# A change to a kernel

A Trainium2 kernel in raw Bass. Each change is traced through the code before it is run; then its result is given, and at the end why.

## The inputs

From the reference program:

~~~python
kernel_name = 'mk_vit_tower_d1_tok_img256_r4_ccaee5'
~~~

The reference program's inputs, by name, type and shape:

~~~text
x: float32 [4, 64, 56, 56]
L0_tok_w1: float32 [192, 64]
L0_tok_b1: float32 [192]
L0_tok_w2: float32 [64, 64]
L0_tok_b2: float32 [64]
L0_tok_pos_emb: float32 [7, 7]
L0_attn_Wq: float32 [64, 64]
L0_attn_Wk: float32 [64, 64]
L0_attn_Wv: float32 [64, 64]
L0_ffn_Wr: float32 [64, 8]
L0_ffn_br: float32 [8]
L0_ffn_W1: float32 [8, 64, 128]
L0_ffn_b1: float32 [8, 128]
L0_ffn_W2: float32 [8, 128, 64]
L0_ffn_b2: float32 [8, 64]
L0_ffn_gamma: float32 [64]
L0_ffn_beta: float32 [64]
~~~

## The kernel

This version passes the check below. Parts that the changes do not touch are left out, as marked.

~~~python
import math
import numpy as np
import concourse.bass as bass
from concourse import mybir
from contextlib import ExitStack
F32 = mybir.dt.float32
F16 = mybir.dt.float16
BF16 = mybir.dt.bfloat16
I32 = mybir.dt.int32
LOW = F16
ALU = mybir.AluOpType
ACT = mybir.ActivationFunctionType
AX = mybir.AxisListType
B, C, HT = 4, 64, 56
WS, NH = 4, 8
WT = WS * WS
NTOK = HT * HT
NW = HT // WS
NPAIR = NW * NW // 2
TILES = -(-NTOK // 128)
UT = 5
UPB = TILES // UT
UNITS = B * UPB
UP = UT * 4
UC = UP * WT
UTOK = UT * 128
HF = UTOK // 2
NE, NF = 8, 128
EPS = 1e-5
RW = HT + 2
RAWW = 6 + HT * RW + 2
KC = 448
NKC = NTOK // KC
CAPACITY = float(math.ceil(B * NTOK * 1.25 / NE))
HEAD_ROWS = 20
C_ID, C_REP, C_HEAD, C_PAR, C_WIN, C_EDGE = 0, 128, 384, 392, 408, 410
C_RANK = C_EDGE + TILES * WT
C_DIAG = C_RANK + NE
C_END = C_DIAG + B
# ... lines 40 to 67 left out
W_END = 722
def vit_tower(nc, x, wts, Wq, Wk, Wv, Wr, br, W1, b1_t, W2, fb2, gamma, beta, cst, out, tok):
    ctx = ExitStack()
    with ctx:
        def sb(name, shape, dt=F32):
            return ctx.enter_context(nc.sbuf_tensor(name, shape, dt))
        def sem(name):
            return ctx.enter_context(nc.semaphore(name))
        bank = [ctx.enter_context(nc.psum_tensor(f"bank{i}", [128, 512], F32)) for i in range(8)]
        xw = sb("xw", [128, UNITS * UC])
        x3 = xw[:, :].rearrange("p (t c) -> p t c", c=C)
        h = sb("h", [128, B * TILES, C])
        xv = sb("xv", [128, B * TILES, C])
        xt = sb("xt", [128, B * TILES * 128], F16)
        cs = sb("cs", [128, C_END])
# ... lines 83 to 95 left out
        at = [0]
        def cut(n, dt=F32):
            words = n if dt in (F32, I32) else -(-n // 2)
            a = scr[:, at[0]:at[0] + words]
            at[0] += words
            assert at[0] <= 22300, at[0]
            return a if dt == F32 else a.bitcast(dt)
        raw = [cut(RAWW) for _ in range(2)]
        xu = [cut(384) for _ in range(2)]
        qb = [cut(UP * 32).rearrange("p (n q) -> p n q", q=32) for _ in range(2)]
        km = cut(UP * 128).rearrange("p (n h k) -> p n h k", h=NH, k=WT)
        v2 = cut(384)
        rs = cut(768)
        kk = cut(UC)
        vb = [cut(8 * 3 * 2 * C).rearrange("p (n c) -> p n c", c=C) for _ in range(2)]
        s1 = cut(UTOK)
        mx, den, rden = (cut(UT * NH) for _ in range(3))
        pn = cut(UTOK)
        pts = cut(UTOK)
        o = cut(6 * C)
        ots = cut(384)
        xnu = cut(UTOK, F16).rearrange("p (t c) -> p t c", c=128)
        ln_s = sb("ln_s", [128, 8 * UT])
        ln_c = sb("ln_c", [128, UT * C])
        ln_q = sb("ln_q", [128, UT * C])
        at[0] = 0
        NP = 6
        VLAG = 4
        TAIL = 2
        LEAD = 30
        p32 = [cut(UTOK) for _ in range(NP)]
        qh = [cut(UTOK, F16) for _ in range(3)]
        ql = [cut(UTOK, F16) for _ in range(3)]
        un = cut(UTOK)
        att = cut(UT * C)
        rd = cut(UT)
        mxk = [cut(UT * NKC).rearrange("p (t k) -> p t k", k=NKC) for _ in range(2)]
        mq = cut(UT)
        zm = cut(UT * C, F16).rearrange("p (t c) -> p t c", c=C)
        xt3 = [cut(384) for _ in range(2)]
        hs = [[cut(UTOK) for _ in range(2)] for _ in range(2)]
        y1 = cut(UT * C)
        yo = [cut(UT * C).rearrange("p (t c) -> p t c", c=C) for _ in range(2)]
        y2 = [cut(UT * C) for _ in range(2)]
        w2f = ln_q[:, 0:C]
        wd = cut(NE * (NF + 2 * C)).rearrange("p (e c) -> p e c", e=NE)
        w1d, w2d = wd[:, :, 0:NF], wd[:, :, NF:NF + 2 * C]
        b1d = cut(NE)
        pick = [cut(128) for _ in range(NE)]
# ... lines 145 to 156 left out
        a3 = sb("a3", [128, 3, 128], BF16)
        wvx = sb("wvx", [128, 66])
        sc = sb("sc", [128, 4])
        wr = sb("wr", [64, NE])
# ... lines 161 to 163 left out
        S = {n: sem(n) for n in (
# ... lines 165 to 240 left out
            def __init__(self, eng, name):
                self.eng, self.sem, self.n = eng, S[name], 0
            def __call__(self, ins, lag=0, meanwhile=None):
                self.n += 1
                ins.then_inc(self.sem, 1)
                if meanwhile:
                    meanwhile()
                if self.n > lag:
                    self.eng.wait_ge(self.sem, self.n - lag)
        def halves(ap):
            return ap.rearrange("p (n q) -> p n q", q=WT)
        def bc(ap, shape):
            return ap.to_broadcast(shape)
        def tk(ap, c=C):
            return ap.rearrange("p (t c) -> p t c", c=c)
        def unit_tiles(u):
            return slice(u * UT, u * UT + UT)
        jobs, njobs, maxima_jobs, shift_job, finish_job = {}, 0, {}, {}, {}
        for g in range(-LEAD, UNITS * TILES):
            jobs[g] = []
            for j in range(UNITS):
                k = g - TILES * j
                for n in range(UT * NKC):
                    if k == 2 - LEAD + n * TILES // (UT * NKC):
                        jobs[g].append(("M", j, n, njobs))
                        njobs += 1
                        maxima_jobs[j] = njobs
            for j in range(UNITS):
                k = g - TILES * j
                if k == TILES + VLAG + 2 and j < UNITS - 1:
                    finish_job[j] = njobs
                    jobs[g].append(("F", j, 0, njobs))
                    njobs += 1
                for kind, first, step in (("T", shift_job, -2), ("Q", {}, -LEAD)):
                    if k == step:
                        first[j] = njobs
                        for hf in range(2):
                            jobs[g].append((kind, j, hf, njobs))
                            njobs += 1
        finish_job[UNITS - 1] = njobs
        SIDES = ((0, 2), (1, 3, 4))
        SIDE_AT = (0, 256)
        def hidden_at(i):
            side = next(z for z in range(2) if i in SIDES[z])
            return SIDE_AT[side] + 128 * SIDES[side].index(i)
        def chosen(n):
            return bank[7 if n == 1 else 1]
        @block.sync
        def _(sp):
            def load_x(b):
                head = HEAD_ROWS if b == 0 else 0
                image = []
                for hf in range(2):
                    off = 4 * (1 - hf)
                    image.append(raw[b % 2][64 * hf:64 * hf + 64, off:off + HT * RW].rearrange("p (r c) -> p r c", c=RW))
                    if head:
                        sp.dma_start(image[hf][:, 0:head, 0:HT], x[b, :, 2:2 + head, :]).then_inc(S["image_head_loaded"], 16)
                for hf, im in enumerate(image):
                    sp.dma_start(im[:, head:HT - 2, 0:HT], x[b, :, 2 + head:HT, :]).then_inc(S[f"image_loaded{b % 2}"], 16)
                    sp.dma_start(im[:, HT - 2:HT, 0:HT], x[b, :, 0:2, :]).then_inc(S[f"image_loaded{b % 2}"], 16)
# ... lines 301 to 319 left out
            def bands(u):
                sp.wait_ge(S[f"tokens_out{u % 2}"], 16 * (u // 2 + 1))
                b, s_ = u // UPB, u % UPB
                for a_ in range(8 * UT * s_ // NW, min(NW, 8 * UT * (s_ + 1) // NW)):
                    dst = out[b].rearrange("(a i b j) c -> a b i (j c)", a=NW, i=WS, b=NW)[a_]
                    src = tok[b].rearrange("(n i j) c -> n i (j c)", i=WS, j=WS)[a_ * NW:(a_ + 1) * NW]
                    sp.dma_start(dst, src).then_inc(S["out_stored"], 16)
# ... lines 327 to 337 left out
        def _(g):
# ... lines 339 to 350 left out
            def wrap(b, r0=0, r1=HT):
                if r1 < HT:
                    g.wait_ge(S["image_head_loaded"], 32)
                else:
                    g.wait_ge(S[f"image_loaded{b % 2}"], 64 * (b // 2 + 1))
                rows = raw[b % 2][64:128, 0:HT * RW].rearrange("p (r c) -> p r c", c=RW)
                ch(g.tensor_copy(rows[:, r0:r1, HT:HT + 2], rows[:, r0:r1, 0:2]))
            def order(b, wi):
                band = raw[b % 2][:, 6 + wi * WS * RW:6 + (wi + 1) * WS * RW].rearrange("p (i c) -> p i c", c=RW)
                src = band[:, :, 0:56].rearrange("p i (m q) -> p m i q", q=8)[:, :, :, 0:4]
                at0 = b * UPB * UC + wi * (NW // 2) * WT
                dst = xw[:, at0:at0 + (NW // 2) * WT].rearrange("p (m i q) -> p m i q", i=WS, q=WS)
                g.tensor_copy(dst, src).then_inc(S["band_ordered"], 1)
                g.wait_ge(S["band_ordered"], NW * b + wi + 1)
            def v_mask(u):
                g.wait_ge(S["repeated_copied"], u + 1)
                if u >= 2:
                    g.wait_ge(S["win_out_ready"], u - 1)
                for q in range(2):
                    r = slice(32 * q, 32 * q + 32)
                    g.tensor_tensor(vb[u % 2][r, :, 16 * q:16 * q + 16], rs[r, :].rearrange("p (n c) -> p n c", c=16),
                                    bc(cs[r, C_PAR:C_PAR + 16].rearrange("p (o c) -> p o c", o=1), [32, 48, 16]), ALU.mult).then_inc(S["values_placed_pool"], 1)
                    g.wait_ge(S["values_placed_pool"], 2 * u + q + 1)
            def s_shift(u):
                g.wait_ge(S["scores_max_ready"], 2 * u + 2)
                s = s1.rearrange("p (n k) -> p n k", k=WT)
                g.tensor_tensor(s, s, bc(mx.rearrange("p (n o) -> p n o", o=1), [128, UT * NH, WT]), ALU.subtract).then_inc(S["scores_shifted"], 1)
                g.wait_ge(S["scores_shifted"], u + 1)
            def p_norm(u):
                g.wait_ge(S["win_exp_ready"], 2 * u + 2)
                g.tensor_tensor(pn.rearrange("p (n k) -> p n k", k=WT), pn.rearrange("p (n k) -> p n k", k=WT),
                                bc(rden.rearrange("p (n o) -> p n o", o=1), [128, UT * NH, WT]), ALU.mult).then_inc(S["win_probs_ready"], 1)
                g.wait_ge(S["win_probs_ready"], u + 1)
            def root(n, stats):
                var, y = (stats[:, k * UT:(k + 1) * UT] for k in (3, 4))
                g.wait_ge(S["variance_ready"], n + 1)
                g.tensor_tensor(y, var, nhalf[:, :], ALU.pow).then_inc(S["root_ready"], 1)
            wrap(0, 0, HEAD_ROWS)
            for wi in range(NW):
# ... lines 390 to 392 left out
                if wi == 5:
                    g.wait_ge(S["win_weights_loaded"], NW1)
                    g.tensor_tensor(bias[:, :, :], cs[:, C_EDGE:C_EDGE + TILES * WT].rearrange("p (t k) -> p t k", k=WT),
                                    bc(posq.rearrange("p (o k) -> p o k", o=1), [128, TILES, WT]), ALU.add).then_inc(S["setup_done"], 1)
                    g.wait_ge(S["setup_done"], 2)
            for u in range(UNITS + 3):
# ... lines 399 to 412 left out
            g.wait_ge(S["product_max_ready"], 1)
            g.partition_all_reduce(sc[:, 1:2], sc[:, 0:1], 128, bass.bass_isa.ReduceOp.max).then_inc(S["product_max_ready"], 1)
            def add_beta(i):
                g.wait_ge(S["expert_input_ready"], i + 1)
                hu = h[:, unit_tiles(i), :]
                ch(g.tensor_tensor(hu, hu, bc(ber[:, :].rearrange("p (o c) -> p o c", o=1), [128, UT, C]), ALU.add))
# ... lines 419 to 426 left out
            def out_rest(u):
                g.wait_ge(S["out_normed"], u + 1)
                y3 = tk(y2[u % 2])
                ch(g.tensor_tensor(y3, y3, bc(gar[:, :].rearrange("p (o c) -> p o c", o=1), [128, UT, C]), ALU.mult))
                if u >= 2:
                    g.wait_ge(S[f"tokens_out{u % 2}"], 16 * (u // 2))
                g.tensor_tensor(yo[u % 2], y3, h[:, unit_tiles(u), :], ALU.add).then_inc(S["out_ready"], 1)
                g.wait_ge(S["out_ready"], u + 1)
            for u in range(UNITS):
                g.wait_ge(S["expert_input_transposed"], u + 1)
                g.wait_ge(S["second_weights_ready"], 2 * (u // UPB) + 2)
                x3u = x3[:, unit_tiles(u), :]
                g.tensor_tensor(x3u, x3u, bc(b2s[:, u // UPB, :].rearrange("p (o c) -> p o c", o=1), [128, UT, C]), ALU.add).then_inc(S["residual_biased"], 1)
                if u >= 1:
                    root(2 * UNITS + u - 1, ln_s3[(u - 1) % 2])
# ... lines 442 to 447 left out
        def _(a):
# ... lines 449 to 453 left out
            def x_copy(u):
                b, s_ = u // UPB, u % UPB
                a.wait_ge(S["band_ordered"], NW * b + min(NW, -(-UP * (s_ + 1) // (NW // 2))))
                if u >= 2:
                    a.wait_ge(S["qkv_ready"], u - 1)
                a.activation(xu[u % 2][:, 0:UC], xw[:, u * UC:(u + 1) * UC], ACT.Copy).then_inc(S["x_copied"], 1)
            a.wait_ge(S["buffers_zeroed"], 1)
            x_copy(0)
            for u in range(UNITS + 4):
                e, f, d, g = u - 1, u - 2, u - 3, u - 4
                if 0 <= d < UNITS:
                    a.wait_ge(S["win_out_transposed"], d + 1)
                    if d >= 1:
                        a.wait_ge(S["projection_ready"], d)
                    a.activation(ots, bank[7][:, 0:384], ACT.Copy).then_inc(S["win_out_t_copied"], 1)
                if 0 <= f < UNITS:
                    a.wait_ge(S["probs_transposed"], f + 1)
                    if f >= 1:
                        a.wait_ge(S["win_out_ready"], f)
                    for i, n in ((0, 512), (1, 128)):
                        a.activation(pts[:, 512 * i:512 * i + n], bank[3 + i][:, 0:n], ACT.Copy).then_inc(S["probs_t_copied"], 1)
                if u < UNITS:
                    a.wait_ge(S["qkv_ready"], u + 1)
                    if u >= 2:
                        a.wait_ge(S["win_scores_ready"], u - 1)
                    for hf in range(2):
                        r = slice(64 * hf, 64 * hf + 64)
                        a.activation(qb[u % 2][r, :, 16 * hf:16 * hf + 16], halves(bank[0][r, 0:UC]), ACT.Identity,
                                     bias=bqs[r, :], scale=float(1 / math.sqrt(C / NH))).then_inc(S["queries_placed"], 1)
# ... lines 483 to 490 left out
                if u < UNITS:
# ... lines 492 to 495 left out
                    for i in range(2):
                        l = a.activation(rs[:, 384 * i:384 * i + 384], bank[3 + i][:, 0:384], ACT.Copy)
                        if i == 0:
                            ch(l)
                        else:
                            l.then_inc(S["repeated_copied"], 1)
                if u < UNITS:
# ... lines 503 to 505 left out
                    for q in range(2, 4):
                        r = slice(32 * q, 32 * q + 32)
                        for par in range(2):
                            c0 = 16 * q + 8 * par
                            a.activation(vb[u % 2][r, :, c0:c0 + 8], rs[r, :].rearrange("p (n c) -> p n c", c=16)[:, :, 8 * par:8 * par + 8], ACT.Copy,
                                         scale=cs[r, C_WIN + par:C_WIN + par + 1]).then_inc(S["values_placed_act"], 1)
                if 0 <= g < UNITS:
                    a.wait_ge(S["tokens_transposed"], g + 1)
                    a.activation(xt[:, g * UTOK:(g + 1) * UTOK], bank[2][:, :].bitcast(F16)[:, 0:UTOK], ACT.Copy).then_inc(S["tokens_t_copied"], 1)
                if u + 1 < UNITS:
                    x_copy(u + 1)
            a.wait_ge(S["product_part_ready"], 3)
            a.wait_ge(S["window_phase_done"], 1)
            def q_high(i, hf, idx):
                if i >= 3 and hf == 0:
                    a.wait_ge(S["energies_ready"], 2 * TILES * (i - 2))
                a.wait_ge(S["job_computed"], idx + 1)
                a.activation(qh[i % 3][:, HF * hf:HF * hf + HF], bank[6 + idx % 2][:, 0:HF], ACT.Copy).then_inc(S["query_high"], 1)
            def unnorm(i):
                a.wait_ge(S["step_added"], (i + 1) * TILES)
                if i >= 1:
                    a.wait_ge(S["job_computed"], finish_job[i - 1] + 1)
                for hf in range(2):
                    a.activation(un[:, HF * hf:HF * hf + HF], bank[4 + hf][:, 0:HF], ACT.Copy).then_inc(S["sums_copied"], 1)
            for g in range(-LEAD, UNITS * TILES):
                for kind, i, n, idx in jobs[g]:
                    if kind == "Q":
                        q_high(i, n, idx)
                if g >= 0:
                    if g % TILES == VLAG and g > TILES:
                        unnorm(g // TILES - 1)
                    if g >= NP:
                        a.wait_ge(S["step_added"], g - NP + 1)
                    for hf in range(2):
                        a.wait_ge(S["energies_ready"], 2 * g + hf + 1)
                        a.activation(p32[g % NP][:, HF * hf:HF * hf + HF], bank[(2 * g + hf) % 4][:, 0:HF], ACT.Exp, scale=sc[:, 1:2]).then_inc(S["exp_ready"], 1)
            unnorm(UNITS - 1)
            def pick_expert(n):
                for e in range(NE):
                    m = n * NE + e
                    if m >= NE:
                        a.wait_ge(S["expert_added"], m - NE + 1)
                    a.activation(pick[e], ident, ACT.Copy, scale=cf[:, m:m + 1]).then_inc(S["diagonal_ready"], 1)
            for j, (src, dst, n) in enumerate(((3, 4, NE), (3, 4, NE), (17, 18, 2))):
                a.wait_ge(S["logits_shifted"], j + 1)
# ... lines 551 to 554 left out
            for u in range(UNITS):
                a.wait_ge(S["expert_input_transposed"], u + 1)
                if u >= 2:
                    a.wait_ge(S["hidden_sums_ready"], 4 * (u - 1))
                a.activation(xt3[u % 2], bank[0][:, 0:384], ACT.Copy).then_inc(S["expert_input_t_copied"], 1)
                if u >= 2:
                    a.wait_ge(S["expert_out_ready"], u - 1)
                if u % UPB == 0:
                    a.wait_ge(S["first_weights_ready"], 2 * (u // UPB) + 2)
                for k in range(2):
                    for side in range(2):
                        n = 2 * k + side
                        a.wait_ge(S["hidden_sums_ready"], 4 * u + n + 1)
                        bk_ = 2 * (u // UPB) + k
                        c0, w = SIDE_AT[side], 128 * len(SIDES[side])
                        a.activation(hs[u % 2][k][:, c0:c0 + w], bank[2 + n][:, 0:w], ACT.Gelu, bias=b1s[:, bk_:bk_ + 1])\
                            .then_inc(S["hidden_ready"], 1)
                if u // UPB + 1 < B and u % UPB in (1, 2):
                    pick_expert(2 * (u // UPB) + 1 + u % UPB)
        @block.tensor
        def _(t):
# ... lines 576 to 579 left out
            for u in range(UNITS + 4):
# ... lines 581 to 604 left out
                if u < UNITS:
# ... lines 606 to 616 left out
                    for j in range(3):
                        l = t.matmul(bank[2][:, 128 * j:128 * j + 128], xu[u % 2][:, 128 * j:128 * j + 128], wvb, start=True, stop=True)
                    l.then_inc(S["qkv_ready"], 1)
                if 0 <= d < UNITS:
                    t.wait_ge(S["win_out_t_copied"], d + 1)
                    for j in range(3):
                        l = t.matmul(bank[7][:, 128 * j:128 * j + 128], ots[:, 128 * j:128 * j + 128], w2b, start=True, stop=True)
                    l.then_inc(S["projection_ready"], 1)
                if u < UNITS:
# ... lines 626 to 630 left out
                    for j in range(8):
                        for q in range(4):
                            l = t.matmul(bank[3 + j // 4][32 * q:32 * q + 32, j % 4 * 96:j % 4 * 96 + 96], cs[:, C_REP + 32 * j:C_REP + 32 * j + 32],
                                         v2.rearrange("p (n c) -> p n c", c=C)[:, :, 16 * q:16 * q + 16], start=True, stop=True)
                    l.then_inc(S["values_repeated"], 1)
                if 0 <= g < UNITS:
# ... lines 637 to 643 left out
                if 0 <= f < UNITS:
# ... lines 645 to 651 left out
                        t.wait_ge(S["win_out_picked"], f)
                    for p in range(UP):
                        tt, q = p // 4, p % 4
                        w0 = (3 * (p % 8) + p // 8) * 2
                        l = t.matmul(bank[tt // 4][32 * q:32 * q + 32, tt % 4 * 128:tt % 4 * 128 + 128],
                                     pts[:, tt * 128 + 32 * q:tt * 128 + 32 * q + 32], vb[f % 2][:, w0:w0 + 2, :], start=True, stop=True)
                    l.then_inc(S["win_out_ready"], 1)
            t.wait_ge(S["glob_weights_centred"], 3)
            t.wait_ge(S["tokens_t_copied"], UNITS)
            t.matmul(bank[2][:, 0:128], wq2[:, :], wk2[:, :], start=True, stop=True).then_inc(S["glob_products_ready"], 1)
            t.transpose(bank[3][:, 0:64], wv2[:, :], cs[0:64, C_ID:C_ID + 64]).then_inc(S["glob_products_ready"], 1)
            t.wait_ge(S["product_part_ready"], 3)
            t.wait_ge(S["window_phase_done"], 1)
            t.wait_ge(S["tokens_t_copied"], UNITS)
            def xslot(idx):
                if idx >= 2:
                    t.wait_ge(S["job_used"], idx - 1)
                return bank[6 + idx % 2]
            def q_proj(i, hf, idx):
                bk_ = xslot(idx)
                c0 = i * UTOK + hf * HF
                for j in range(3):
                    l = t.matmul(bk_[:, 0:HF], a3[:, j, :], xt[:, c0:c0 + HF], start=j == 0, stop=j == 2)
                l.then_inc(S["job_computed"], 1)
            def q_max(i, n, idx):
                tt, kc = n // NKC, n % NKC
                bk_ = xslot(idx)
                c0 = i // UPB * TILES * 128 + kc * KC
                if n == 0:
                    t.wait_ge(S["query_high"], 2 * i + 2)
                t.matmul(bk_[:, 0:KC], qh[i % 3][:, tt * 128:tt * 128 + 128], xt[:, c0:c0 + KC], start=True, stop=True).then_inc(S["job_computed"], 1)
            def max_rows(i, hf, idx):
                t.wait_ge(S["maxima_ready"], i + 1)
                bk_ = xslot(idx)
                for c0 in (0, 128, 256):
                    lo = hf * HF + c0
                    n = min(128, HF - c0)
                    while n > 0:
                        tt, p0 = lo // 128, lo % 128
                        m = min(n, 128 - p0)
                        l = t.matmul(bk_[0:64, lo - hf * HF:lo - hf * HF + m], zm[:, tt, :], id16[:, p0:p0 + m], start=True, stop=True)
                        lo += m
                        n -= m
                l.then_inc(S["job_computed"], 1)
            def finish(i, _, idx):
                t.wait_ge(S["sums_copied"], 2 * i + 2)
                bk_ = xslot(idx)
                for j in range(UT):
                    l = t.matmul(bk_[:, 66 * j:66 * j + 66], un[:, 128 * j:128 * j + 128], wvx[:, :], start=True, stop=True)
                l.then_inc(S["job_computed"], 1)
            def energies(i, k):
                s = i * TILES + k
                if k == 0:
                    t.wait_ge(S["job_used"], shift_job[i] + 2)
                kt = i // UPB * TILES + k
                for hf in range(2):
                    n = 2 * s + hf
                    if n >= 4:
                        t.wait_ge(S["exp_ready"], n - 3)
                    for j, q in enumerate((qh, ql)):
                        l = t.matmul(bank[n % 4][:, 0:HF], xt[:, kt * 128:kt * 128 + 128], q[i % 3][:, HF * hf:HF * hf + HF], start=j == 0, stop=j == 1)
                    l.then_inc(S["energies_ready"], 1)
            def values(s, n):
                i, k = s // TILES, s % TILES
                kt = i // UPB * TILES + k
                if k == 0 and i >= 1:
                    t.wait_ge(S["sums_copied"], 2 * i)
                t.wait_ge(S["exp_ready"], 2 * (s + n))
                for hf in range(2):
                    c = slice(HF * hf, HF * hf + HF)
                    for m in range(n):
                        side = m if n == 2 else hf
                        last = n == 1 or (k == TILES - 3 and side == 1 - hf)
                        l = t.matmul(bank[4 + hf][64 * side:64 * side + 64, 0:HF], xv[:, kt + m, :], p32[(s + m) % NP][:, c], start=k == 0, stop=last)
                        if hf == 1:
                            l.then_inc(S["step_added"], 1)
            serve = {"Q": q_proj, "M": q_max, "T": max_rows, "F": finish}
            for g in range(-LEAD, UNITS * TILES + VLAG):
                if 0 <= g < UNITS * TILES:
                    energies(g // TILES, g % TILES)
                todo = jobs.get(g, [])
                for kind, i, n, idx in todo[:2]:
                    serve[kind](i, n, idx)
                if g >= VLAG:
                    k = (g - VLAG) % TILES
                    if k == TILES - 1:
                        values(g - VLAG, 1)
                    elif k % 2:
                        values(g - VLAG - 1, 2)
                for kind, i, n, idx in todo[2:]:
                    serve[kind](i, n, idx)
            finish(UNITS - 1, 0, finish_job[UNITS - 1])
            t.wait_ge(S["expert_input_ready"], UNITS - 1)
            for b in range(B - 1):
                t.matmul(bank[4][0:64, 384 + b:385 + b], acc3[:, b, :], ones[:, 0:1], start=True, stop=True)
            for i in range(TILES):
                if i == TILES - UT:
                    t.wait_ge(S["expert_input_ready"], UNITS)
                l = t.matmul(bank[4][0:64, 383 + B:384 + B], x3[:, (B - 1) * TILES + i, :], ones[:, 0:1], start=i == 0, stop=i == TILES - 1)
            l.then_inc(S["router_step_tensor"], 1)
            t.wait_ge(S["router_step_vector"], 1)
            t.matmul(bank[6][0:B, 16:16 + NE], acc3t[0:64, :], wr[:, :], start=True, stop=True).then_inc(S["router_step_tensor"], 1)
            t.wait_ge(S["router_step_vector"], 2)
            t.matmul(bank[6][0:B, 32:32 + NE], ones[0:B, 0:B], rt[0:B, 0:NE], start=True, stop=True).then_inc(S["router_step_tensor"], 1)
            t.wait_ge(S["router_step_vector"], 3)
            t.matmul(bank[6][:, 64:64 + 4 * B * NE], ones[0:B, :], cf[0:B, :], start=True, stop=True).then_inc(S["router_step_tensor"], 1)
            def select(n):
                if n >= 2:
                    t.wait_ge(S["second_weights_ready"], n)
                for e in range(NE):
                    m = n * NE + e
                    t.wait_ge(S["diagonal_ready"], m + 1)
                    t.matmul(chosen(n)[:, 0:NF + 2 * C], pick[e], wd[:, e, :], start=e == 0, stop=e == NE - 1).then_inc(S["expert_added"], 1)
            def second(u):
                if u >= 2:
                    t.wait_ge(S["expert_out_read"], u - 1)
                if u % UPB == 0:
                    t.wait_ge(S["second_weights_ready"], 2 * (u // UPB) + 2)
                t.wait_ge(S["hidden_ready"], 4 * u + 4)
                for i in range(UT):
                    for k in range(2):
                        l = t.matmul(bank[6 + u % 2][:, C * i:C * i + C], hs[u % 2][k][:, hidden_at(i):hidden_at(i) + 128],
                                     w2s[:, 2 * (u // UPB) + k, :], start=k == 0, stop=k == 1)
                l.then_inc(S["expert_out_ready"], 1)
            def turn(u):
                if u >= 1:
                    t.wait_ge(S["expert_input_t_copied"], u)
                for j, i in enumerate((0, 2, 3)):
                    pair = x3[:, u * UT + i:u * UT + i + 2, :].rearrange("p t c -> p (t c)")
                    l = t.transpose(bank[0][:, 128 * j:128 * j + 128], pair, ident)
                l.then_inc(S["expert_input_transposed"], 1)
            t.wait_ge(S["exp_ready"], 2 * UNITS * TILES)
            turn(0)
            t.wait_ge(S["expert_weights_loaded"], 16 * 5)
            select(0)
            select(1)
            for u in range(UNITS):
# ... lines 789 to 793 left out
                for k in range(2):
                    for side in range(2):
# ... lines 796 to 798 left out
                        r, w = slice(64 * side, 64 * side + 64), 128 * len(SIDES[side])
                        t.matmul(bank[2 + n][:, 0:w], w1s[r, 2 * (u // UPB) + k, :], xt3[u % 2][r, 0:w], start=True, stop=True).then_inc(S["hidden_sums_ready"], 1)
                if u >= 1:
                    second(u - 1)
# ... lines 803 to 806 left out
        def _(v_):
            v = v_
            ch = Chain(v, "vector_chain")
            NORM = 6
            def norm_stage(n, j, src, dst, masked, signal=None, meanwhile=None):
# ... lines 812 to 822 left out
                elif j == 4:
                    v.tensor_scalar(var, q, 1.0 / C, EPS, ALU.mult, ALU.add).then_inc(S["variance_ready"], 1)
                else:
                    v.wait_ge(S["root_ready"], n + 1)
# ... lines 827 to 834 left out
            def split(src, dst, n):
                ch(v.tensor_copy(dst[:, :, 0:n], src[:, :, 0:n]))
                return v.tensor_tensor(dst[:, :, C:C + n], src[:, :, 0:n], dst[:, :, 0:n], ALU.subtract)
# ... lines 838 to 847 left out
            for u in range(UNITS + 3):
# ... lines 849 to 866 left out
                if u < UNITS:
# ... lines 868 to 870 left out
                    v.tensor_tensor(v2.rearrange("p (n c) -> p n c", c=128), bank[2][:, 0:384].rearrange("p (n c) -> p n c", c=128),
                                    bc(bvr.rearrange("p (o c) -> p o c", o=1), [128, 3, 128]), ALU.add).then_inc(S["values_biased"], 1)
                if 0 <= e < UNITS:
                    v.wait_ge(S["vector_chain"], score_part)
                    v.wait_ge(S["scores_max_ready"], 2 * e + 1)
                    v.tensor_reduce(mx, s1.rearrange("p (n k) -> p n k", k=WT), AX.X, ALU.max).then_inc(S["scores_max_ready"], 1)
                heads = list(range(NH)) if u < UNITS else []
                def next_key():
                    if heads:
                        hh = heads.pop(0)
                        v.tensor_scalar(km[:, :, hh, :], halves(kk), cs[:, C_HEAD + hh:C_HEAD + hh + 1], None, ALU.mult).then_inc(S["key_head_masked"], 1)
# ... lines 882 to 916 left out
                if 0 <= w < UNITS:
                    for i, n in ((0, 4), (1, 1)):
                        v.wait_ge(S["vector_chain"], o_done - 1 + i)
                        l = v.scalar_tensor_tensor(o3[:, 4 * i:4 * i + n, :], pair[i][:, :, 1, :], cs[:, C_WIN + 1:C_WIN + 2], o3[:, 4 * i:4 * i + n, :],
                                                   ALU.mult, ALU.add)
                        if i == 0:
                            ch(l, 1)
                        else:
                            v.wait_ge(S["vector_chain"], ch.n)
                            l.then_inc(S["win_out_picked"], 1)
                if d >= 0:
# ... lines 928 to 930 left out
                    if d % UPB == UPB - 1:
                        ch(v.tensor_copy(xnu[:, :, 63:64], valid[:, :].rearrange("p (t o) -> p t o", o=1)))
                    elif d % UPB == 0 and d:
                        ch(v.tensor_copy(xnu[:, :, 63:64], ones[:, 0:UT].rearrange("p (t o) -> p t o", o=1)))
                    split(xvu, xnu, 63).then_inc(S["tokens_normed"], 1)
            v.wait_ge(S["glob_weights_loaded"], NW2)
            for wgt in (wq2, wk2, wv2):
                for hf in (1, 0):
                    l = v.tensor_scalar(wgt[:, 64 * hf:64 * hf + 64], wgt[:, 64 * hf:64 * hf + 64], wgt[:, 63:64], None, ALU.subtract)
                    if hf:
                        ch(l)
                l.then_inc(S["glob_weights_centred"], 1)
            v.wait_ge(S["glob_products_ready"], 2)
            ch(v.tensor_copy(wvx[:, 0:64], bank[3][:, 0:64]))
            ch(v.tensor_tensor(wvx[:, 64:66], cs[:, C_ID + 63:C_ID + 65], cs[:, C_ID + 127:C_ID + 129], ALU.add))
            ch(v.tensor_copy(an[:, :], bank[2][:, 0:128]))
            v.tensor_reduce(sc[:, 0:1], an[:, :], AX.X, ALU.max, apply_absolute_value=True).then_inc(S["product_max_ready"], 1)
            v.wait_ge(S["product_max_ready"], 2)
            ch(v.tensor_scalar(sc[:, 1:2], sc[:, 1:2], 1e-30, None, ALU.max))
            ch(v.reciprocal(sc[:, 2:3], sc[:, 1:2]))
            ch(v.tensor_scalar(an[:, :], an[:, :], sc[:, 2:3], None, ALU.mult))
            for j in range(3):
                v.tensor_copy(a3[:, j, :], an[:, :]).then_inc(S["product_part_ready"], 1)
                if j < 2:
                    v.wait_ge(S["product_part_ready"], j + 1)
                    ch(v.tensor_tensor(an[:, :], an[:, :], a3[:, j, :], ALU.subtract))
            v.wait_ge(S["tokens_t_copied"], UNITS)
            v.wait_ge(S["win_out_ready"], UNITS)
            v.memset(zm, 0.0).then_inc(S["window_phase_done"], 1)
            v.wait_ge(S["window_phase_done"], 1)
            def q_low(i, hf, idx):
                v.wait_ge(S["query_high"], 2 * i + hf + 1)
                c = slice(HF * hf, HF * hf + HF)
                v.tensor_tensor(ql[i % 3][:, c], bank[6 + idx % 2][:, 0:HF], qh[i % 3][:, c], ALU.subtract).then_inc(S["job_used"], 1)
            def k_max(i, n, idx):
                v.wait_ge(S["job_computed"], idx + 1)
                if n == 0 and i >= 2:
                    v.wait_ge(S["maxima_ready"], i - 1)
                v.tensor_reduce(mxk[i % 2][:, n // NKC, n % NKC:n % NKC + 1], bank[6 + idx % 2][:, 0:KC], AX.X, ALU.max).then_inc(S["job_used"], 1)
            def q_shift(i, n, idx):
                v.wait_ge(S["job_computed"], idx + 1)
                c = slice(HF * n, HF * n + HF)
                v.tensor_tensor(qh[i % 3][32:64, c], bank[6 + idx % 2][32:64, 0:HF], qh[i % 3][32:64, c], ALU.add).then_inc(S["job_used"], 1)
            def top(i):
                v.wait_ge(S["job_used"], maxima_jobs[i])
                if i >= 1:
                    v.wait_ge(S["job_computed"], shift_job[i - 1] + 2)
                ch(v.tensor_reduce(mq, mxk[i % 2], AX.X, ALU.max))
                v.tensor_scalar(zm[:, :, 63:64], mq.rearrange("p (t o) -> p t o", o=1), -1.0, None, ALU.mult).then_inc(S["maxima_ready"], 1)
            def close(i, idx):
                v.wait_ge(S["job_computed"], idx + 1)
                pr = bank[6 + idx % 2][:, 0:66 * UT].rearrange("p (t c) -> p t c", c=66)
                a3_ = tk(att)
                ch(v.reciprocal(rd.rearrange("p (t o) -> p t o", o=1), pr[:, :, 64:65]))
                ch(v.tensor_scalar(rd, rd, float(C) ** -0.5, None, ALU.mult))
                l = v.tensor_tensor(a3_, pr[:, :, 0:C], bc(rd.rearrange("p (t o) -> p t o", o=1), [128, UT, C]), ALU.mult)
                l.then_inc(S["job_used"], 1)
                v.wait_ge(S["job_used"], idx + 1)
                hu = h[:, unit_tiles(i), :]
                ch(v.tensor_tensor(hu, hu, a3_, ALU.add))
            def close_norm(i, j):
                norm_stage(UNITS + i, j, h[:, unit_tiles(i), :], x3[:, unit_tiles(i), :], i % UPB == UPB - 1, S["expert_input_ready"])
            for g in range(-LEAD, UNITS * TILES + TAIL):
                for kind, i, n, idx in jobs.get(g, ()):
                    if kind == "F":
                        close(i, idx)
                    elif kind == "T":
                        q_shift(i, n, idx)
                    elif kind == "Q":
                        q_low(i, n, idx)
                    else:
                        k_max(i, n, idx)
                if (g + 3) % TILES == 0 and 0 <= (g + 3) // TILES < UNITS:
                    top((g + 3) // TILES)
                i, j = divmod(g - (TILES + VLAG + 2) - 1, TILES)
                if 0 <= i < UNITS - 1 and j < NORM - 1:
                    close_norm(i, j)
                if 0 <= i < UNITS - 1 and j == NORM + 4:
                    close_norm(i, NORM - 1)
                if j == NORM + 6 and i % UPB == UPB - 1 and 0 <= i < UNITS - 1:
                    b = i // UPB
                    v.wait_ge(S["expert_input_ready"], i + 1)
                    ch(v.tensor_reduce(acc3[:, b, :], x3[:, b * TILES:(b + 1) * TILES, :].rearrange("p t c -> p c t"), AX.X, ALU.add))
            close(UNITS - 1, finish_job[UNITS - 1])
            for j in range(NORM):
                close_norm(UNITS - 1, j)
            v.wait_ge(S["router_step_tensor"], 1)
            v.tensor_scalar(acc3t[0:64, :], bank[4][0:64, 384:384 + B], 1.0 / NTOK, None, ALU.mult).then_inc(S["router_step_vector"], 1)
            v.wait_ge(S["router_step_tensor"], 2)
            R = lambda j, n=NE: rt[0:B, 8 * j:8 * j + n]
            ch(v.tensor_tensor(R(1), bank[6][0:B, 16:16 + NE], brr[:, :], ALU.add))
            def softmax(src, dst, k):
                ch(v.tensor_reduce(R(2, 1), src, AX.X, ALU.max))
                v.tensor_scalar(R(3), src, R(2, 1), None, ALU.subtract).then_inc(S["logits_shifted"], 1)
                v.wait_ge(S["router_exp_ready"], k)
                ch(v.tensor_reduce(R(5, 1), R(4), AX.X, ALU.add))
                ch(v.reciprocal(R(6, 1), R(5, 1)))
                return v.tensor_scalar(dst, R(4), R(6, 1), None, ALU.mult)
            softmax(R(1), R(0), 1).then_inc(S["router_step_vector"], 1)
            v.wait_ge(S["router_step_tensor"], 3)
            ch(v.tensor_scalar(R(7), bank[6][0:B, 32:32 + NE], float(NTOK), None, ALU.mult))
            ch(v.tensor_scalar(R(8), R(7), CAPACITY, None, ALU.is_gt))
            ch(v.reciprocal(R(9), R(7)))
            ch(v.tensor_scalar(R(9), R(9), CAPACITY, -1.0, ALU.mult, ALU.add))
            ch(v.tensor_tensor(R(9), R(9), R(8), ALU.mult))
            ch(v.tensor_scalar(R(9), R(9), 1.0, None, ALU.add))
            ch(v.tensor_tensor(R(9), R(9), R(0), ALU.mult))
            ch(softmax(R(9), R(1), 2))
            for k in range(2):
                hot = R(12 + k)
                ch(v.tensor_reduce(R(10 + k, 1), R(1), AX.X, ALU.max))
                ch(v.tensor_scalar(R(14), R(1), R(10 + k, 1), None, ALU.is_equal))
                ch(v.tensor_tensor(R(14), R(14), cs[0:B, C_RANK:C_RANK + NE], ALU.mult))
                ch(v.tensor_reduce(R(15, 1), R(14), AX.X, ALU.max))
                ch(v.tensor_scalar(hot, cs[0:B, C_RANK:C_RANK + NE], R(15, 1), None, ALU.is_equal))
                if k == 0:
                    ch(v.scalar_tensor_tensor(R(1), hot, -2.0, R(1), ALU.mult, ALU.add))
            ch(v.tensor_copy(R(16, 1), R(10, 1)))
            ch(v.tensor_copy(R(16, 2)[:, 1:2], R(11, 1)))
            ch(v.tensor_reduce(R(2, 1), R(16, 2), AX.X, ALU.max))
            v.tensor_scalar(R(17, 2), R(16, 2), R(2, 1), None, ALU.subtract).then_inc(S["logits_shifted"], 1)
            v.wait_ge(S["router_exp_ready"], 3)
            ch(v.tensor_reduce(R(5, 1), R(18, 2), AX.X, ALU.add))
            ch(v.reciprocal(R(6, 1), R(5, 1)))
            ch(v.tensor_scalar(R(19, 2), R(18, 2), R(6, 1), None, ALU.mult))
# ... lines 1056 to 1070 left out
            def choose(n):
                v.wait_ge(S["expert_added"], NE * n + NE)
                b2_ = b2s[:, n // 2, :]
                w1p, w2p, b2p, gt = chosen(n)[:, 0:128], chosen(n)[:, 128:192], chosen(n)[:, 192:256], gate[:, n:n + 1]
                v.tensor_copy(w1s[:, n, :], w1p).then_inc(S["first_weights_ready"], 1)
                if n % 2 == 0:
                    ch(v.tensor_scalar(b2_, b2p, gt, None, ALU.mult))
                else:
                    ch(v.scalar_tensor_tensor(b2_, b2p, gt, b2_, ALU.mult, ALU.add))
                v.wait_ge(S["first_weights_ready"], n + 1)
                v.tensor_scalar(w2s[:, n, :], w2p, gt, None, ALU.mult).then_inc(S["second_weights_ready"], 1)
            choose(0)
            choose(1)
            def norm_head(u, src):
                s, m, q, var = (ln_s3[u % 2][:, k * UT:(k + 1) * UT] for k in range(4))
                c3, q3 = tk(ln_c3[u % 2]), tk(ln_q[:, :])
                ch(v.tensor_reduce(s, src, AX.X, ALU.add))
                ch(v.tensor_scalar(m, s, 1.0 / C, None, ALU.mult))
                ch(v.tensor_tensor(c3, src, bc(m.rearrange("p (t o) -> p t o", o=1), [128, UT, C]), ALU.subtract))
                ch(v.tensor_tensor(q3, c3, c3, ALU.mult))
                ch(v.tensor_reduce(q, q3, AX.X, ALU.add))
                v.tensor_scalar(var, q, 1.0 / C, EPS, ALU.mult, ALU.add).then_inc(S["variance_ready"], 1)
            def norm_tail(u):
                y = ln_s3[u % 2][:, 4 * UT:5 * UT]
                v.wait_ge(S["root_ready"], 2 * UNITS + u + 1)
                if u >= 2:
                    v.wait_ge(S["out_ready"], u - 1)
                v.tensor_tensor(tk(y2[u % 2]), tk(ln_c3[u % 2]), bc(y.rearrange("p (t o) -> p t o", o=1), [128, UT, C]), ALU.mult)\
                    .then_inc(S["out_normed"], 1)
# ... lines 1100 to 1113 left out
_W = ["x", "wts", "Wq", "Wk", "Wv", "Wr", "br", "W1", "b1_t", "W2", "fb2", "gamma", "beta", "cst"]
def kernel(**i):
# ... lines 1116 to 1122 left out
    for hf in range(2):
# ... lines 1124 to 1138 left out
    for name in _W:
        arrays[f"in_{name}"] = np.ascontiguousarray(given[name])
        args.append(nc.dram_tensor(f"in_{name}", arrays[f"in_{name}"].shape, mybir.dt.from_np(arrays[f"in_{name}"].dtype), kind="ExternalInput").ap())
    args.append(nc.dram_tensor("out", (B, NTOK, C), F32, kind="ExternalOutput").ap())
    args.append(nc.dram_tensor("tokens", (B, TILES * 128, C), F32, kind="Internal").ap())
# ... lines 1144 to 1147 left out
~~~

## The check

Each version is built for the chip and then run in the instruction-level simulator with its race detector on. The run must end, and the outputs must be finite and agree with the reference within bounds. A version can fail by a data race, a semaphore race, a deadlock, NaN or inf, wrong values, a read of memory that it has not written, or a refusal by the build. The simulator fills memory that was never written with NaN and refuses most reads of bytes that still belong to an earlier tile.

## Change 1, to the kernel above

~~~diff
--- before.py
+++ after.py
@@ -119,14 +119,16 @@
         ln_c = sb("ln_c", [128, UT * C])
         ln_q = sb("ln_q", [128, UT * C])
         at[0] = 0
-        NP = 6
-        VLAG = 4
+        GROUP = 5
+        NP = 2 * GROUP
+        CLOSE = TILES + GROUP + 2
         TAIL = 2
-        LEAD = 30
+        LEAD = 34
+        JOBS = 3
         p32 = [cut(UTOK) for _ in range(NP)]
         qh = [cut(UTOK, F16) for _ in range(3)]
         ql = [cut(UTOK, F16) for _ in range(3)]
-        un = cut(UTOK)
+        un = cut(HF)
         att = cut(UT * C)
         rd = cut(UT)
         mxk = [cut(UT * NKC).rearrange("p (t k) -> p t k", k=NKC) for _ in range(2)]
@@ -267,17 +269,19 @@
                         maxima_jobs[j] = njobs
             for j in range(UNITS):
                 k = g - TILES * j
-                if k == TILES + VLAG + 2 and j < UNITS - 1:
+                if k == CLOSE and j < UNITS - 1:
                     finish_job[j] = njobs
                     jobs[g].append(("F", j, 0, njobs))
                     njobs += 1
-                for kind, first, step in (("T", shift_job, -2), ("Q", {}, -LEAD)):
+                for kind, first, step in (("T", shift_job, -3), ("Q", {}, -LEAD)):
                     if k == step:
                         first[j] = njobs
                         for hf in range(2):
                             jobs[g].append((kind, j, hf, njobs))
                             njobs += 1
         finish_job[UNITS - 1] = njobs
+        def job_bank(idx):
+            return bank[5 + idx % JOBS]
         SIDES = ((0, 2), (1, 3, 4))
         SIDE_AT = (0, 256)
         def hidden_at(i):
@@ -520,19 +524,18 @@
                 if i >= 3 and hf == 0:
                     a.wait_ge(S["energies_ready"], 2 * TILES * (i - 2))
                 a.wait_ge(S["job_computed"], idx + 1)
-                a.activation(qh[i % 3][:, HF * hf:HF * hf + HF], bank[6 + idx % 2][:, 0:HF], ACT.Copy).then_inc(S["query_high"], 1)
+                a.activation(qh[i % 3][:, HF * hf:HF * hf + HF], job_bank(idx)[:, 0:HF], ACT.Copy).then_inc(S["query_high"], 1)
             def unnorm(i):
                 a.wait_ge(S["step_added"], (i + 1) * TILES)
                 if i >= 1:
                     a.wait_ge(S["job_computed"], finish_job[i - 1] + 1)
-                for hf in range(2):
-                    a.activation(un[:, HF * hf:HF * hf + HF], bank[4 + hf][:, 0:HF], ACT.Copy).then_inc(S["sums_copied"], 1)
+                a.activation(un, bank[4][:, 0:HF], ACT.Copy).then_inc(S["sums_copied"], 1)
             for g in range(-LEAD, UNITS * TILES):
                 for kind, i, n, idx in jobs[g]:
                     if kind == "Q":
                         q_high(i, n, idx)
                 if g >= 0:
-                    if g % TILES == VLAG and g > TILES:
+                    if g % TILES == GROUP and g > TILES:
                         unnorm(g // TILES - 1)
                     if g >= NP:
                         a.wait_ge(S["step_added"], g - NP + 1)
@@ -664,9 +667,9 @@
             t.wait_ge(S["window_phase_done"], 1)
             t.wait_ge(S["tokens_t_copied"], UNITS)
             def xslot(idx):
-                if idx >= 2:
-                    t.wait_ge(S["job_used"], idx - 1)
-                return bank[6 + idx % 2]
+                if idx >= JOBS:
+                    t.wait_ge(S["job_used"], idx - JOBS + 1)
+                return job_bank(idx)
             def q_proj(i, hf, idx):
                 bk_ = xslot(idx)
                 c0 = i * UTOK + hf * HF
@@ -694,10 +697,14 @@
                         n -= m
                 l.then_inc(S["job_computed"], 1)
             def finish(i, _, idx):
-                t.wait_ge(S["sums_copied"], 2 * i + 2)
+                t.wait_ge(S["sums_copied"], i + 1)
                 bk_ = xslot(idx)
                 for j in range(UT):
-                    l = t.matmul(bk_[:, 66 * j:66 * j + 66], un[:, 128 * j:128 * j + 128], wvx[:, :], start=True, stop=True)
+                    for c0 in (128 * j, 128 * j + 64):
+                        r = slice(64 * (c0 // HF), 64 * (c0 // HF) + 64)
+                        c = c0 % HF
+                        p = c0 - 128 * j
+                        l = t.matmul(bk_[p:p + 64, 66 * j:66 * j + 66], un[r, c:c + 64], wvx[r, :], start=True, stop=True)
                 l.then_inc(S["job_computed"], 1)
             def energies(i, k):
                 s = i * TILES + k
@@ -711,35 +718,24 @@
                     for j, q in enumerate((qh, ql)):
                         l = t.matmul(bank[n % 4][:, 0:HF], xt[:, kt * 128:kt * 128 + 128], q[i % 3][:, HF * hf:HF * hf + HF], start=j == 0, stop=j == 1)
                     l.then_inc(S["energies_ready"], 1)
-            def values(s, n):
+            def values(s):
                 i, k = s // TILES, s % TILES
                 kt = i // UPB * TILES + k
                 if k == 0 and i >= 1:
-                    t.wait_ge(S["sums_copied"], 2 * i)
-                t.wait_ge(S["exp_ready"], 2 * (s + n))
+                    t.wait_ge(S["sums_copied"], i)
+                t.wait_ge(S["exp_ready"], 2 * s + 2)
                 for hf in range(2):
-                    c = slice(HF * hf, HF * hf + HF)
-                    for m in range(n):
-                        side = m if n == 2 else hf
-                        last = n == 1 or (k == TILES - 3 and side == 1 - hf)
-                        l = t.matmul(bank[4 + hf][64 * side:64 * side + 64, 0:HF], xv[:, kt + m, :], p32[(s + m) % NP][:, c], start=k == 0, stop=last)
-                        if hf == 1:
-                            l.then_inc(S["step_added"], 1)
+                    l = t.matmul(bank[4][64 * hf:64 * hf + 64, 0:HF], xv[:, kt, :], p32[s % NP][:, HF * hf:HF * hf + HF], start=k == 0, stop=k == TILES - 1)
+                l.then_inc(S["step_added"], 1)
             serve = {"Q": q_proj, "M": q_max, "T": max_rows, "F": finish}
-            for g in range(-LEAD, UNITS * TILES + VLAG):
+            for g in range(-LEAD, UNITS * TILES + GROUP):
                 if 0 <= g < UNITS * TILES:
                     energies(g // TILES, g % TILES)
-                todo = jobs.get(g, [])
-                for kind, i, n, idx in todo[:2]:
+                for kind, i, n, idx in jobs.get(g, ()):
                     serve[kind](i, n, idx)
-                if g >= VLAG:
-                    k = (g - VLAG) % TILES
-                    if k == TILES - 1:
-                        values(g - VLAG, 1)
-                    elif k % 2:
-                        values(g - VLAG - 1, 2)
-                for kind, i, n, idx in todo[2:]:
-                    serve[kind](i, n, idx)
+                if g >= GROUP and g % GROUP == GROUP - 1:
+                    for s in range(g - 2 * GROUP + 1, g - GROUP + 1):
+                        values(s)
             finish(UNITS - 1, 0, finish_job[UNITS - 1])
             t.wait_ge(S["expert_input_ready"], UNITS - 1)
             for b in range(B - 1):
@@ -961,16 +957,16 @@
             def q_low(i, hf, idx):
                 v.wait_ge(S["query_high"], 2 * i + hf + 1)
                 c = slice(HF * hf, HF * hf + HF)
-                v.tensor_tensor(ql[i % 3][:, c], bank[6 + idx % 2][:, 0:HF], qh[i % 3][:, c], ALU.subtract).then_inc(S["job_used"], 1)
+                v.tensor_tensor(ql[i % 3][:, c], job_bank(idx)[:, 0:HF], qh[i % 3][:, c], ALU.subtract).then_inc(S["job_used"], 1)
             def k_max(i, n, idx):
                 v.wait_ge(S["job_computed"], idx + 1)
                 if n == 0 and i >= 2:
                     v.wait_ge(S["maxima_ready"], i - 1)
-                v.tensor_reduce(mxk[i % 2][:, n // NKC, n % NKC:n % NKC + 1], bank[6 + idx % 2][:, 0:KC], AX.X, ALU.max).then_inc(S["job_used"], 1)
+                v.tensor_reduce(mxk[i % 2][:, n // NKC, n % NKC:n % NKC + 1], job_bank(idx)[:, 0:KC], AX.X, ALU.max).then_inc(S["job_used"], 1)
             def q_shift(i, n, idx):
                 v.wait_ge(S["job_computed"], idx + 1)
                 c = slice(HF * n, HF * n + HF)
-                v.tensor_tensor(qh[i % 3][32:64, c], bank[6 + idx % 2][32:64, 0:HF], qh[i % 3][32:64, c], ALU.add).then_inc(S["job_used"], 1)
+                v.tensor_tensor(qh[i % 3][32:64, c], job_bank(idx)[32:64, 0:HF], qh[i % 3][32:64, c], ALU.add).then_inc(S["job_used"], 1)
             def top(i):
                 v.wait_ge(S["job_used"], maxima_jobs[i])
                 if i >= 1:
@@ -979,7 +975,7 @@
                 v.tensor_scalar(zm[:, :, 63:64], mq.rearrange("p (t o) -> p t o", o=1), -1.0, None, ALU.mult).then_inc(S["maxima_ready"], 1)
             def close(i, idx):
                 v.wait_ge(S["job_computed"], idx + 1)
-                pr = bank[6 + idx % 2][:, 0:66 * UT].rearrange("p (t c) -> p t c", c=66)
+                pr = job_bank(idx)[:, 0:66 * UT].rearrange("p (t c) -> p t c", c=66)
                 a3_ = tk(att)
                 ch(v.reciprocal(rd.rearrange("p (t o) -> p t o", o=1), pr[:, :, 64:65]))
                 ch(v.tensor_scalar(rd, rd, float(C) ** -0.5, None, ALU.mult))
@@ -1000,9 +996,9 @@
                         q_low(i, n, idx)
                     else:
                         k_max(i, n, idx)
-                if (g + 3) % TILES == 0 and 0 <= (g + 3) // TILES < UNITS:
-                    top((g + 3) // TILES)
-                i, j = divmod(g - (TILES + VLAG + 2) - 1, TILES)
+                if (g + 6) % TILES == 0 and 0 <= (g + 6) // TILES < UNITS:
+                    top((g + 6) // TILES)
+                i, j = divmod(g - CLOSE - 1, TILES)
                 if 0 <= i < UNITS - 1 and j < NORM - 1:
                     close_norm(i, j)
                 if 0 <= i < UNITS - 1 and j == NORM + 4:
~~~

### Trace

1. Hunks in order.
 - Constants: `NP` 6→10, `VLAG` gone, `GROUP = 5`, `CLOSE = TILES + GROUP + 2`, `LEAD` 30→34, `JOBS = 3`. `un` shrinks from 640 to 320 words, and later `cut` buffers move.
 - Job table: "F" at `CLOSE`, "T" at -3, new `job_bank` over banks 5, 6, 7.
 - Scalar: `q_high` bank; `unnorm` makes one copy from bank 4 with one `sums_copied`; its trigger is `GROUP`.
 - Tensor: `xslot`, `finish` (ten 64-row matmuls), `values` (one step, bank 4 only), main loop in groups of five.
 - Vector: `job_bank` in `q_low`, `k_max`, `q_shift`, `close`; `top` three trips earlier; `CLOSE` in the norm schedule.

2. Numbers: TILES=25, UNITS=20, UTOK=640, HF=320, NKC=7, so 35 "M" jobs per unit and CLOSE=32. Jobs total 700 M + 40 Q + 40 T + 19 F = 798, so the last finish has index 798, bank 5+0=5. No `VLAG` use remains in the printed lines.

3. Space. p32 6400, qh and ql 960 each (8320), un 320, att 320, rd 5, mxk 70, mq 5, zm 160 (9200), xt3 768, hs 2560, y1 320, yo and y2 640 each (14128), wd 2048, b1d 8, pick 1024: 17208 words against 22300. Further cuts may sit in lines 145 to 156; the window phase already ends at 21864. The growth is 2240 words, and 5092 remain.

4. Does a moved buffer overwrite live window data? p32 (0..6400) lies on `raw`; qh and ql reach into `xu` and `qb`; `zm` (9040..9200) lies in `km`. The first such writer is `v.memset(zm, 0.0)`, behind `tokens_t_copied` UNITS and `win_out_ready` UNITS; by then the score matmuls reading `km` have fed the whole chain. Scalar and tensor wait for `window_phase_done`. `wd` moves from 11888..13936 to 14128..16176, so it now touches `vb[1]` (from 15664) as well as `vb[0]`. The wait before its DMA is in lines left out (301 to 319), so that point stays open.

5. `values` ring. Group trips are g=9, 14, …, 504. At g=9, `range(g - 2 * GROUP + 1, g - GROUP + 1)` is 0..4; at g=29 it is 20..24; at g=504 it is 495..499. The guard drops g=4, so every step runs once. Scalar at g=10 waits `step_added` 1, supplied at tensor trip 9; at g=15 it waits 6, supplied by values(5) at tensor trip 14. Trip 14 first needs energies(14), whose n=29 waits `exp_ready` 26, step 12: scalar reaches that without step 5. Slot reuse (step g-10) is covered, since the increment sits on the second half and matmuls complete in order.

6. Bank 4 accumulation. Half 0 writes partitions 0..63, half 1 writes 64..127, each with `start=k == 0`. Could the second start wipe the first half's bits? The Trainium skill's PSUM page gives the zero region as the bank times the quadrants written; these are quadrants 0-1 and 2-3, so they are independent. Next unit's k=0 waits `sums_copied` i; values(25) waits for 1, given by unnorm(0).

7. `unnorm` order. Scalar at g=30 runs unnorm(0), waiting `step_added` 25, supplied at tensor trip 29, which needs exp step 27 only. Tensor trip 34 (values 25..29) needs exp step 32, after unnorm(0). F(0) at g=32 waits `sums_copied` 1; energies(32) there needs exp step 30, past unnorm. unnorm(1) at g=55 waits for F(0)'s `job_computed`, long done. Last: unnorm(19) after scalar's loop waits 500, met at g=504; F(18) is at 482, inside the table. No cycle.

8. Three job banks. `xslot` waits `job_used` idx-2 for idx≥3, meaning jobs 0..idx-3 are used: exactly the earlier holder of the bank. Tensor, scalar and vector walk `jobs[g]` in one order. The old split `todo[:2]`/`todo[2:]` did not reorder jobs. A "Q" at g=16 needs scalar past exp(15), which needs values(5) from trip 14; that holds. Bank 5's window-phase reader was the vector engine, and it is covered by the wait for `window_phase_done` at the tensor's phase start.

9. Shift schedule. M trips for unit i are k=-32+25n//35, first -32, last -8; Q is at -34. `top` is at k=-6, after all M; T at -3 waits `maxima_ready` i+1, which vector gives without any T of that unit. The next unit's first M is at 25i-7 and uses the other `mxk`. k_max of unit i+2 starts at 25i+18, past top(i). Q(i+3) at 25i+41 reuses the qh slot after unit i's last energies at 25i+24, and also waits for them. `zm` is rewritten only after T(i-1).

10. `finish` values. c0 runs 0, 64, …, 576; 320 is 5·64, so no block straddles. c0=256 gives rows 0..63, column 256; c0=320 gives rows 64..127, column 0, p=64. Formerly each half held a share of the steps and the 128-row contraction summed them, so the two 64-row halves of `wvx` had to carry the same weights. The denominator column is `e63 + e127`, one per half. So 64-row slices yield full sums for their own tokens. Operand starts 0 and 64 match on `un` and `wvx`, and the output start is p; both are legal tile positions.

11. Collision in `finish`? c0=192 (rows 0-63, partitions 64-127) is followed by c0=256 (rows 0-63, partitions 0-63), then c0=320 (rows 64-127, partitions 64-127), all in one bank. The same page says TensorE writes from different row tiles into one bank and quadrant may collide, that software must keep them apart, and that four or more fp32 columns raise the error. Here 66 columns are written and no wait lies between. On the chip this is a real exposure. The check is the simulator, where these are in-order accesses of one engine to disjoint columns (66j to 66j+65; within one j, disjoint partitions). Whether its detector judges row tiles of one engine is not shown by any printed line.

12. Later phases. finish(19) uses bank 5, read by `close` before the router waits. Bank 4's router columns 384..387 follow finish(19), which waited `sums_copied` 20. Banks 6 and 7 get router and `select` writes only after vector steps that follow `close`. Bank 5 (hidden n=3) is written after all of that too.

13. Norm schedule. close_norm(18) has its last stage at 450+33+10=493, below 502; the acc3 reduction for i=14 is at 395. Stage waits inside `norm_stage` are partly left out and unchanged.

14. Weighing: counts, rings, maxima and sums all close. Riskiest new access is the row-tiled write of `finish` into one bank, closed for bytes by disjoint `66 * j` columns but not for chip concurrency; next is the moved `wd` under an unseen wait. No certain fault was met, so a pass is expected, with B the main alternative.

Verdict before the run: it passes the check (chance of passing: 71 in 100).

### Result

The version failed with a data race.

~~~text
PsumBankConflict: PSUM bank conflict (core 0): PE WRITE(bank7) and the earlier PE WRITE(bank7) both use PSUM bank 7, partitions 64-95, and nothing orders them: the earlier instruction is PE instruction #2173 and engine PE is only synchronized with PE instructions through #2159. PSUM collision: two Tensor Engine matmuls from different row tiles (stationary operands at SBUF partitions 0 and 64, tiling mode 64x64) write the same PSUM bank quadrant (partitions 64-127 and 64-127) without ordering. The PE array runs different row tiles of one tiling mode concurrently; on trn2 this is NRT error 1004 (PSUM_COLLISION) at 4 or more fp32 columns per matmul and silently wrong sums at 1-2 columns.
Prior Instruction I-7508 :  PE Matmult out=[dt.float32@bank7_set+32834:[[512, 64], [1, 66]]] in=[dt.float32@wvx_set:[[66, 64], [1, 66]], dt.float32@scr_set+8512:[[22300, 64], [1, 64]]] start_tensor_calc=True stop_tensor_calc=True tile_size=(64, 64) tile_position=(0, 64) 
Current Instruction I-7510 :  PE Matmult out=[dt.float32@bank7_set+32900:[[512, 64], [1, 66]]] in=[dt.float32@wvx_set+4224:[[66, 64], [1, 66]], dt.float32@scr_set+1435520:[[22300, 64], [1, 64]]] start_tensor_calc=True stop_tensor_calc=True tile_size=(64, 64) tile_position=(64, 64) 
~~~

## Trying a fix

Step 11 already found this fault: the message's prior PE write is block c0=192 (`wvx` row 0, `scr_set+8512`), the current one c0=320 (`wvx_set+4224`, row 64), both on partitions 64-127 of bank 7. `finish` must wait for its row-0 matmuls before its row-64 ones; one wait at c0=HF supplies that.

~~~diff
--- before.py
+++ after.py
@@ -164,4 +164,5 @@
         gar, ber = (sb(n, [128, C]) for n in ("gar", "ber"))
         ones = sb("ones", [128, 128])
+        low_rows_done = sem("low_rows_done")
         S = {n: sem(n) for n in (
             "consts_loaded",
@@ -705,4 +706,7 @@
                         c = c0 % HF
                         p = c0 - 128 * j
+                        if c0 == HF:
+                            l.then_inc(low_rows_done, 1)
+                            t.wait_ge(low_rows_done, i + 1)
                         l = t.matmul(bk_[p:p + 64, 66 * j:66 * j + 66], un[r, c:c + 64], wvx[r, :], start=True, stop=True)
                 l.then_inc(S["job_computed"], 1)
~~~

Blocks 0 to 256 use rows 0-63, blocks 320 to 576 rows 64-127, so one wait separates all such pairs. The increment sits on block 256, the last of the first five, and `finish` runs once per unit in order, so i + 1 is exact. `job_computed` keeps its count, and other jobs reach the bank behind `job_used`. One more semaphore is taken. The main risk is a hidden later fault, such as the moved `wd` over `vb[1]`. Chance of passing: 80 in 100.

The patched version passed the check.

The run confirms that one wait per `finish` orders the two row tiles and that `low_rows_done` and its counts end cleanly; the patched version was not run on a chip. The patch cures the fault and gives up only the overlap of the two row tiles inside `finish`. The forecast's risk, `wd` over `vb[1]`, rested on left-out lines; the passing run reported no race there.

## Why change 1 failed

The deciding rule is in the Trainium skill's PSUM page and the message: TensorE writes from different row tiles of one tiling mode must not share a bank and quadrant without ordering. Disjoint columns do not help. A chip would be harmed too: the page measured error 1004 at four or more fp32 columns, and these matmuls write 66. The former kernel was protected by its 128-row `un[:, 128 * j:128 * j + 128]`.

The trace in hindsight. Step 11 found the place and cited the right rule, then set it aside with "Whether its detector judges row tiles of one engine is not shown by any printed line". It weighed these writes as in-order accesses of one engine to disjoint columns, yet the rule it cited already leaves the ordering of such writes to software. Step 14 named this write the riskiest new access but still concluded "No certain fault was met", though the hazard occurs in every `finish`. Step 10's "both are legal tile positions" covers each matmul alone, not the pair.

Step 2 also miscounts, and step 12 takes over its bank: 700+40+40+19 is 799, so `finish_job[UNITS - 1]` is 799 and its bank is 5 + 799 % 3 = 6, not 5. The conclusion of step 12 stands: the router's bank 6 write waits for `router_step_vector`, which the vector engine raises after `close`. The patched version leaves this job numbering as it was.

To carry over. When a change splits one full-height matmul into partial-row matmuls, list for each the stationary start partition, the tiling mode and the output bank and quadrant: two different row tiles of one tiling mode on one bank and quadrant with no wait or explicit drain between them are a fault, even with disjoint columns on one engine.
